# A change to a kernel

A Trainium2 kernel in raw Bass. Each change is traced through the code before it is run; then its result is given, and at the end why.

## The inputs

From the reference program:

~~~python
kernel_name = 'mk_seq_postln_d2_jaxref_r4_a4c859'
~~~

The reference program's inputs, by name, type and shape:

~~~text
L0_attn_x: float32 [2, 2048, 256]
L0_attn_q_w: float32 [256, 256]
L0_attn_k_w: float32 [256, 256]
L0_attn_v_w: float32 [256, 256]
L0_attn_o_w: float32 [256, 256]
L0_ffn_w_freq_real: float32 [256, 256]
L0_ffn_w_freq_imag: float32 [256, 256]
L0_ffn_bias: float32 [256]
L1_attn_w_qkv: float32 [256, 1536]
L1_attn_b_qkv: float32 [1536]
L1_attn_w_fc: float32 [512, 256]
L1_attn_b_fc: float32 [256]
L1_attn_gamma: float32 [256]
L1_attn_beta: float32 [256]
L1_ffn_centroids: float32 [8, 256]
L1_ffn_ln_g: float32 [8, 256]
L1_ffn_ln_b: float32 [8, 256]
L1_ffn_w1: float32 [8, 256, 1024]
L1_ffn_b1: float32 [8, 1024]
L1_ffn_w2: float32 [8, 1024, 256]
L1_ffn_b2: float32 [8, 256]
~~~

## The kernel

This version passes the check below. Parts that the changes do not touch are left out, as marked.

~~~python
from contextlib import ExitStack
import functools
import numpy as np
import concourse.bass as bass
from concourse import mybir
F32 = mybir.dt.float32
BF16 = mybir.dt.bfloat16
I32 = mybir.dt.int32
ALU = mybir.AluOpType
ACTF = mybir.ActivationFunctionType
X = mybir.AxisListType.X
P = 128
BATCHES, LENGTH, D = 2, 2048, 256
TOKENS = BATCHES * LENGTH
KC = D // P
BLOCKS = TOKENS // P
TILE = 512
BPT = TILE // P
TILES = TOKENS // TILE
HEADS, HD = 16, 16
GH = 4
GROUPS = HEADS // GH
BPB = LENGTH // P
QT = LENGTH // TILE
EXTRA = 32
TERMS = [(0, 0), (0, 1), (0, 2), (1, 0), (1, 1), (2, 0)]
MAX_ROWS = (1, 3, 5)
H1, DX = 8, 64
PAIRS = H1 * DX // P
EXPERTS, FF = 8, 1024
FC = FF // P
SLOT_TILES = BLOCKS + EXPERTS - 1
ROW = D + 2
MASKED = -1e30
GRAM_STEP = 2
FOLD_LAG = 3
FOLD_PULL, ROUTE_PULL = 1, 2
TURN_LAG = 6
PULL_A, PULL_B = 3, 1.7
NO_TOKEN = 1 << 20
REGION = TOKENS + P
SMALL = 8 + 32 + 64 + 40 + 40 + 8
ROWS_AHEAD, W1_AHEAD = 6, 3
class Signal:
    def __init__(self, nc, ctx, name, step=1):
        self.sem, self.step, self.n = ctx.enter_context(nc.semaphore(name)), step, 0
    def done(self, ins):
        ins.then_inc(self.sem, self.step)
        self.n += self.step
        return (self, self.n)
class Waits:
    def __init__(self):
        self.seen = {}
    def __call__(self, engine, *marks):
        need = {}
        for signal, n in [m for m in marks if m is not None]:
            need[signal] = max(n, need.get(signal, 0))
        for signal, n in need.items():
            if self.seen.get((id(engine), signal), 0) < n:
                engine.wait_ge(signal.sem, n)
                self.seen[(id(engine), signal)] = n
def program(nc, t, out):
    ctx = ExitStack()
    with ctx:
        pe, act, dve, pool, sp = nc.tensor, nc.scalar, nc.vector, nc.gpsimd, nc.sync
        wait = Waits()
        def signal(name, step=1):
            return Signal(nc, ctx, name, step)
        def sb(name, shape, dt=F32):
            return ctx.enter_context(nc.sbuf_tensor(name, shape, dt))
        by_pe, by_act, by_dve, by_pool = (signal(n) for n in ("by_pe", "by_act", "by_dve", "by_pool"))
        OPS = 2 * GH * LENGTH * 2
        PRING = 2 * GH
        VBYTES = BLOCKS * HEADS * (HD + 1) * 4
        big = sb("big", [P, (3 * OPS + PRING * 4096 + VBYTES) // 4])
        def carve(at, shape, dt=F32, parts=P):
            size = 2 if dt == BF16 else 4
            n = int(np.prod(shape))
            assert at % 4 == 0 and at + n * size <= 3 * OPS + PRING * 4096 + VBYTES
            v = big[0:parts, at // 4:(at + n * size) // 4]
            if dt != F32:
                v = v.bitcast(dt)
            if len(shape) > 1:
                names = " ".join(f"a{i}" for i in range(len(shape)))
                v = v.rearrange(f"p ({names}) -> p {names}", **{f"a{i}": s for i, s in enumerate(shape)})
            return v
        AT_P, AT_V = 3 * OPS, 3 * OPS + PRING * 4096
# ... lines 88 to 109 left out
        pair = [ctx.enter_context(nc.psum_tensor(f"pair{i}", [P, 2 * TILE], F32)) for i in range(2)]
        single = [ctx.enter_context(nc.psum_tensor(f"single{i}", [P, TILE], F32)) for i in range(4)]
        bank = [pair[0][:, 0:TILE], pair[0][:, TILE:], pair[1][:, 0:TILE], pair[1][:, TILE:]] + \
               [s[:, :] for s in single]
        split_dram = nc.dram_tensor("split_dram", [2, 3, D, TOKENS], BF16).ap()
        routed_dram = nc.dram_tensor("routed_dram", [EXPERTS * REGION + P, ROW], F32).ap()
        def load(dst, src, name, engine=sp):
            s = signal(name, 16)
            return s.done(engine.dma_start(dst, src))
        x_view = t["L0_attn_x"].rearrange("b (n p) d -> p (b n) d", p=P)
# ... lines 120 to 122 left out
        AT_A = 2 * OPS
# ... lines 124 to 128 left out
        AT_SPEC = OPS
# ... lines 130 to 153 left out
        PROJECT_BANKS = (2, 3, 7)
# ... lines 155 to 205 left out
        def project_tile(tile):
# ... lines 207 to 210 left out
            for side, scale in ((0, 1.0 / np.sqrt(HD)), (1, 1.0)):
                for m in range(KC):
# ... lines 213 to 228 left out
                    middle = by_act.done(act.activation(parts[s][:, 1, :], rest[s][:, :], ACTF.Copy))
                    wait(pool, middle)
                    low = by_pool.done(pool.tensor_tensor(parts[s][:, 2, :], rest[s][:, :], parts[s][:, 1, :],
                                                          ALU.subtract))
                    wait(sp, low)
                    part_free[s] = store_sig[s].done(sp.dma_start(
                        split_dram[side, :, m * P:(m + 1) * P, cols].rearrange("a p n -> p a n"), parts[s][:, :, :]))
# ... lines 236 to 258 left out
        def load_operands(u):
            b, g = units[u]
            s = u % 3
            chunk = g * GH * HD // P
            first_tile = b * LENGTH // TILE
            wait(sp, *[stored[side, chunk, first_tile + i] for side in range(2) for i in range(LENGTH // TILE)])
            if u < 3:
                if s == 1:
                    wait(sp, spectral_ready)
                if s == 2:
                    wait(sp, projected_at[TILES - 1], *part_free, v_ready[TILES - 1], part_last, padded)
                sp_src = t["c_key_rows"].bitcast(BF16)
                for h in range(GH):
                    op_sig[s].done(sp.dma_start(k_op[s][0:EXTRA, h, :], sp_src))
            else:
                wait(sp, op_free[s])
            op_sig[s].done(sp.dma_start(q_op[s][0:EXTRA, :, :, :], t["c_query_rows"].bitcast(BF16)[:, g, :, :, :]))
            for i, (q_part, k_part) in enumerate(TERMS):
                rows = slice(EXTRA + i * HD, EXTRA + (i + 1) * HD)
                q_src, k_src = (split_dram[side, part, g * GH * HD:(g + 1) * GH * HD, b * LENGTH:(b + 1) * LENGTH]
                                .rearrange("(h r) n -> r h n", h=GH) for side, part in ((0, q_part), (1, k_part)))
                op_sig[s].done(sp.dma_start(k_op[s][rows, :, :], k_src))
                for qt in range(QT):
                    op_ready[u] = op_sig[s].done(sp.dma_start(q_op[s][rows, qt, :, :],
                                                              q_src[:, :, qt * TILE:(qt + 1) * TILE]))
        ring_free = [None] * 3
        ring_at = 0
        def ring():
            nonlocal ring_at
            i = ring_at % 3
            ring_at += 1
            wait(pe, ring_free[i])
            return 4 + i, i
# ... lines 292 to 298 left out
        def max_chunks(u):
# ... lines 300 to 302 left out
            for qt in range(QT):
                pm = part_max[n_max % 2]
                reduced = None
                for r in range(BPT):
                    qb = qt * BPT + r
                    left = (r + 1) * P
                    per = max(1, TILE // left)
                    pieces = [([h], c, TILE) for h in range(GH) for c in range(qt)]
                    pieces += [(list(range(h, h + per)), qt, left) for h in range(0, GH, per)] if per in (1, 2, 4) \
                        else [([h], qt, left) for h in range(GH)]
                    for heads, c, width in pieces:
                        b, i = ring()
                        wait(pe, op_ready[u], masks_in, identb_in)
                        for n, h in enumerate(heads):
                            mm = pe.matmul(bank[b][:, n * width:(n + 1) * width],
                                           q_op[s][:, qt, h, r * P:(r + 1) * P],
                                           k_op[s][:, h, c * TILE:c * TILE + width], start=True, stop=True)
                            if c == qt:
                                mm = pe.matmul(bank[b][:, (n + 1) * width - P:(n + 1) * width], ident_b[:, :],
# ... lines 322 to 324 left out
                        reduced = ring_free[i] = by_dve.done(dve.tensor_reduce(
                            pm[:, r, heads[0]:heads[0] + len(heads), c],
                            bank[b][:, 0:len(heads) * width].rearrange("p (h n) -> p h n", n=width), X, ALU.max))
                        for n in [n for n, (at, _) in enumerate(later) if at <= ring_at][::-1]:
                            later.pop(n)[1]()
                        yield
# ... lines 331 to 336 left out
                wait(dve, negated)
                wait(pool, negated, parts_read[m])
                high = by_pool.done(pool.tensor_copy(mp[:, 0, :], neg_max[:, :]))
                wait(pool, high)
                rested = by_pool.done(pool.tensor_tensor(max_rest[:, :], neg_max[:, :], mp[:, 0, :], ALU.subtract))
                wait(pool, rested)
                middle = by_pool.done(pool.tensor_copy(mp[:, 1, :], max_rest[:, :]))
                wait(pool, middle)
                low = last_low = by_pool.done(pool.tensor_tensor(mp[:, 2, :], max_rest[:, :], mp[:, 1, :],
                                                                 ALU.subtract))
                later.append((ring_at + TURN_LAG, functools.partial(send_maxima, u, qt, m, low)))
        def send_maxima(u, qt, m, low):
# ... lines 349 to 355 left out
            copied = ring_free[i] = by_dve.done(dve.tensor_copy(max_t[m][:, :], bank[b].bitcast(BF16)[0:n, 0:P]))
            wait(sp, copied)
            for a, row in enumerate(MAX_ROWS):
                dst = q_op[u % 3][row:row + 1, qt, :, :].rearrange("o h n -> o (h n)")
                sent = max_sig[m].done(sp.dma_start(dst, max_t[m][a * GH * BPT:(a + 1) * GH * BPT, :]))
            max_rows_in[u, qt] = max_t_free[m] = sent
        pair_free = [None, None]
# ... lines 363 to 367 left out
        last_normalized = None
        normalized = {}
        def pairs_of(qt):
            out = [[(2 * i, 0, 0), (2 * i + 1, 0, TILE)] for i in range(2 * qt)]
            k = qt * BPT
            return out + [[(k, 0, 0), (k + 1, P, TILE)], [(k + 2, 2 * P, 2 * P), (k + 3, 3 * P, TILE)]]
        def pull(source, n):
            for _ in range(n):
                if next(source, StopIteration) is StopIteration:
                    return
        def products(job):
            nonlocal sums_free
            u, qt, pieces, tiles, exps, first, last = job
            b, g = units[u]
            if first:
                wait(pe, sums_free)
            for n, (kb, q0, at) in enumerate(pieces):
                wait(pe, *exps)
                for h in range(GH):
                    mm = pe.matmul(sums[32 * h:32 * h + HD + 1, q0:TILE], v_aug[:, b * BPB + kb, g * GH + h, :],
                                   p_ring[tiles[h]][:, at:at + TILE - q0], start=(first and n == 0),
                                   stop=(last and n == 1), skip_group_check=True)
                done = by_pe.done(mm)
                if n == 1:
                    for i in tiles:
                        p_free[i] = done
                    if last:
                        finish_tile(u, qt, done)
                yield
        def finish_tile(u, qt, summed):
            nonlocal sums_free, n_acc
            b, g = units[u]
            a = n_acc % 2
            n_acc += 1
            wait(act, summed, acc_free[a])
            sums_free = copied = by_act.done(act.activation(acc_t[a][:, :], sums, ACTF.Copy))
            put_off.append([3, functools.partial(divide_tile, u, qt, a, copied)])
        def divide_tile(u, qt, a, copied):
# ... lines 406 to 417 left out
            dst = tok[:, blk:blk + BPT, g * GH * HD:(g + 1) * GH * HD].rearrange("p r (h n) -> p r h n", h=GH)
            normalized[u, qt] = last_normalized = ring_free[i] = by_dve.done(dve.tensor_tensor(
                dst, view[:, :, :, 0:HD], recip_l[:, :, :].unsqueeze(3).broadcast_to([P, BPT, GH, HD]), ALU.mult))
        def all_max_chunks():
            for u in range(len(units)):
                yield from max_chunks(u)
            while later:
                later.pop(0)[1]()
        def run_put_off(force=False):
            for entry in list(put_off):
                entry[0] -= 1
                if force or entry[0] <= 0:
                    put_off.remove(entry)
                    entry[1]()
        for tile in range(QT):
            for _ in project_tile(tile):
                pass
        load_operands(0)
        spectral_ready = fold_spectral()
        load_operands(1)
        ahead = all_max_chunks()
        for tile in range(QT, TILES):
            for _ in project_tile(tile):
                pull(ahead, PULL_A)
        wait(sp, pad_set)
        padded = load(routed_dram[EXPERTS * REGION:, :], pad_row, "padded")
        load_operands(2)
        wait(dve, bank_free[7])
        sums_free = by_dve.done(dve.memset(sums, 0.0))
        for i in range(PRING):
            p_free[i] = v_ready[TILES - 1]
        for b in range(4):
            wait(pe, bank_free[b])
        waiting, put_off = None, []
        owed = 0.0
        for u in range(len(units)):
            s = u % 3
            for qt in range(QT):
                while (u, qt) not in max_rows_in:
                    pull(ahead, 1)
                pairs = pairs_of(qt)
                for n_pairs, pieces in enumerate(pairs):
                    lo, hi = pieces[0][2], pieces[1][2] + TILE - pieces[1][1]
                    work = products(waiting) if waiting else iter(())
                    tiles, exps = [], []
                    for h in range(GH):
                        ps = n_pair % 2
                        n_pair += 1
                        wait(pe, pair_free[ps], max_rows_in[u, qt])
                        for kb, q0, at in pieces:
                            mm = pe.matmul(pair[ps][:, at:at + TILE - q0], k_op[s][:, h, kb * P:(kb + 1) * P],
                                           q_op[s][:, qt, h, q0:TILE], start=True, stop=True)
                            if kb >= qt * BPT:
                                mm = pe.matmul(pair[ps][:, at:at + P], ident_b[:, :], masks[:, 0, :],
                                               start=False, stop=True, skip_group_check=True)
                        scored = by_pe.done(mm)
                        pt = n_p % PRING
                        n_p += 1
                        wait(act, scored, p_free[pt])
                        pair_free[ps] = by_act.done(act.activation(p_ring[pt][:, lo:hi], pair[ps][:, lo:hi], ACTF.Exp))
                        tiles.append(pt)
                        exps.append(pair_free[ps])
                        owed += PULL_B
                        while owed >= 1:
                            if max_unit <= u + 1:
                                pull(ahead, 1)
                            owed -= 1
                        run_put_off()
                        if h % 2:
                            pull(work, 1)
                    pull(work, 10)
                    waiting = (u, qt, pieces, tiles, exps, n_pairs == 0, n_pairs == len(pairs) - 1)
            op_free[s] = scored
            if u + 3 < len(units):
                load_operands(u + 3)
        pull(products(waiting), 10)
        run_put_off(True)
        attention_done = normalized[len(units) - 1, QT - 1]
        by_pe_last = acc_free[(n_acc - 1) % 2]
        small = sb("small", [P, SMALL])
        spectral_bias = sb("spectral_bias", [P, D])
        fc_bias = sb("fc_bias", [1, D])
        columns = sb("columns", [P, 2 * EXPERTS * KC + EXPERTS * FC])
        cent_t = sb("cent_t", [P, KC, EXPERTS])
        tile_expert = sb("tile_expert", [1, 40], I32)
        position = sb("position", [P, BLOCKS], I32)
        tile_row = sb("tile_row", [1, 40], I32)
        pad_at = sb("pad_at", [1, EXPERTS], I32)
        scores1_stat = sb("scores1_stat", [P, 3, PAIRS])
        shift = sb("shift", [P, 2, BPT])
        W_BYTES = EXPERTS * KC * FF * 4
        w1 = carve(0, [EXPERTS, KC, FF])
        w2 = carve(W_BYTES, [EXPERTS, FC, D])
        AT_X = AT_P - W_BYTES // EXPERTS
        EARLY = (AT_X - W_BYTES) * EXPERTS // W_BYTES
        attn1 = carve(AT_X, [PAIRS, P])
        attn1_t = carve(AT_X + 2048, [PAIRS, P])
        bv_wide = carve(AT_X + 4096, [PAIRS, P])
        staged = carve(AT_X + 6144, [P])
        wqk = carve(AT_P, [KC, 2 * H1 * DX])
        wfc = carve(AT_P + 8192, [PAIRS, D])
        folded_fc = carve(AT_P + 12288, [PAIRS, D])
        wv = carve(AT_P + 16384, [KC, H1 * DX])
        gram_k_row = carve(AT_P + 20480, [H1 * DX], parts=1)
        gram_k = carve(AT_P + 22528, [KC, H1 * DX])
        gram = carve(AT_P + 26624, [KC, D + 1])
        turned_x = [carve(AT_V + i * 4096, [KC, TILE]) for i in range(2)]
        ow = carve(AT_V + 8192, [KC, D])
        gamma = carve(AT_V + 8192, [D])
        beta = carve(AT_V + 9216, [D])
        channel = [carve(AT_V + 10240 + b * 2048, [KC, D]) for b in range(BATCHES)]
        pad_tile = carve(AT_V + 10240, [ROW])
        res = [carve(AT_V + 14336 + i * 4096, [BPT, D]) for i in range(2)]
        wv_t = carve(AT_V + 22528, [PAIRS, D])
        bq = carve(AT_V + 26624, [H1 * DX], parts=1)
        bk_wide = carve(AT_V + 28672, [H1 * DX])
        b2_all = carve(AT_V + VBYTES - 8192, [EXPERTS, D])
        channel_bias = [acc_t[1][:, b * D:(b + 1) * D] for b in range(BATCHES)]
        scratch = acc_t[0]
        before = scratch[:, 344:344 + P]
        wait(sp, attention_done, by_pe_last)
        wait(act, attention_done, by_pe_last)
        ow_in = load(ow[:, :, :], t["L0_attn_o_w"].rearrange("(c p) n -> p c n", p=P), "ow_in", act)
        res_sig = [signal(f"res_in{i}", 16) for i in range(2)]
        res_in = {}
        def load_x(g):
            res_in[g] = res_sig[g % 2].done(sp.dma_start(res[g % 2][:, :, :], x_view[:, g * BPT:(g + 1) * BPT, :]))
        load_x(0)
        load_x(1)
        bias_in = load(spectral_bias[:, :], t["L0_ffn_bias"].unsqueeze(0).broadcast_to([P, D]), "bias_in", act)
        stage_in = signal("stage_in", 16)
        n_g, n_f = EXPERTS * KC, EXPERTS * FC
        rows = 0
        for src in (t["L1_ffn_ln_g"].rearrange("e (c p) -> (e c) p", p=P),
                    t["L1_ffn_ln_b"].rearrange("e (c p) -> (e c) p", p=P),
                    t["L1_ffn_b1"].rearrange("e (c p) -> (e c) p", p=P),
                    t["L1_ffn_centroids"].rearrange("e (c p) -> (e c) p", p=P),
                    t["L1_attn_b_qkv"][2 * H1 * DX:].rearrange("(a p) -> a p", p=P)):
            params_in = stage_in.done(act.dma_start(staged[rows:rows + src.shape[0], :], src))
            rows += src.shape[0]
        n_staged = rows
        ch_in = signal("channel_in", 16)
        w_qkv1 = t["L1_attn_w_qkv"].rearrange("(c p) n -> p c n", p=P)
        b_qkv1 = t["L1_attn_b_qkv"].unsqueeze(0)
        ch_in.done(act.dma_start(wv[:, :, :], w_qkv1[:, :, 2 * H1 * DX:]))
        ch_in.done(act.dma_start(wqk[:, :, :], w_qkv1[:, :, 0:2 * H1 * DX]))
        ch_in.done(act.dma_start(wfc[:, :, :], t["L1_attn_w_fc"].rearrange("(h e) n -> e h n", e=P)))
        ch_in.done(act.dma_start(bq, b_qkv1[:, 0:H1 * DX]))
        ch_in.done(act.dma_start(bk_wide, b_qkv1[:, H1 * DX:2 * H1 * DX].broadcast_to([P, H1 * DX])))
        ch_in.done(act.dma_start(fc_bias[:, :], t["L1_attn_b_fc"].unsqueeze(0)))
        ch_in.done(act.dma_start(before, t["c_before"]))
        channel_in = ch_in.done(act.dma_start(small[:, :], t["c_small"]))
        w_sig = signal("experts_in", 16)
        w2_view = t["L1_ffn_w2"].rearrange("e (c p) n -> p e c n", p=P)
        def load_experts(first):
            mark = None
            if first:
                for e in range(EXPERTS):
                    mark = w_sig.done(sp.dma_start(w1[:, e, :, :],
                                                   t["L1_ffn_w1"][e].rearrange("(c p) f -> p c f", p=P)))
            for e in range(EARLY) if first else range(EARLY, EXPERTS):
                mark = w_sig.done(sp.dma_start(w2[:, e, :, :], w2_view[:, e, :, :]))
            return mark
        TURN_BANKS, PRODUCT_BANKS, ROUTE_BANK, FOLD_BANKS = (0, 1), (2, 3, 4), 5, (6, 7)
# ... lines 582 to 585 left out
        def product_bank():
            nonlocal n_mult
            n_mult += 1
            return PRODUCT_BANKS[n_mult % len(PRODUCT_BANKS)]
        def turn(g, ready):
# ... lines 591 to 594 left out
            for c, b in enumerate(TURN_BANKS):
# ... lines 596 to 599 left out
                wait(act, turned, turn_free[slot])
                bank_free[b] = by_act.done(act.activation(turned_x[slot][:, c, :], bank[b], ACTF.Copy))
            return slot, bank_free[TURN_BANKS[1]]
        def multiply(turned, weight, *ready):
            slot, copied = turned
            banks = [product_bank() for _ in range(2)]
            wait(pe, copied, *ready)
            marks = []
            for half, b in enumerate(banks):
                wait(pe, bank_free[b])
                for j in range(2):
                    r = 2 * half + j
                    for c in range(KC):
                        mm = pe.matmul(bank[b][:, j * D:(j + 1) * D], turned_x[slot][:, c, r * P:(r + 1) * P],
                                       weight[:, c, :], start=(c == 0), stop=(c == KC - 1))
                marks.append(by_pe.done(mm))
            turn_free[slot] = marks[-1]
            return banks, marks
        def add_to(dst, banks, summed, addend, *ready):
            for half, b in enumerate(banks):
                wait(dve, summed[half], *ready)
                bank_free[b] = by_dve.done(dve.tensor_tensor(
                    dst[:, 2 * half:2 * half + 2, :], bank[b].rearrange("p (j n) -> p j n", j=2), addend(half), ALU.add))
            return bank_free[banks[1]]
# ... lines 624 to 637 left out
        def norm_end(begun, srcs, dsts, engine):
# ... lines 639 to 643 left out
            if engine is dve:
                for r in range(n):
                    mark = by_dve.done(dve.tensor_scalar(dsts[r], srcs[r], moments[:, m, r, 0:1], rstd[:, m, r:r + 1],
                                                         ALU.subtract, ALU.mult))
                return mark
            shifted = by_dve.done(dve.scalar_tensor_tensor(shift[:, m, 0:n], moments[:, m, 0:n, 0], -1.0,
                                                           rstd[:, m, 0:n], ALU.mult, ALU.mult))
            wait(act, shifted)
            for r in range(n):
                mark = by_act.done(act.activation(dsts[r], srcs[r], ACTF.Identity, bias=shift[:, m, r:r + 1],
# ... lines 654 to 656 left out
        def norm_later(rows, eps, ready, then):
            begun_norms.append((norm_begin(rows, eps, ready), rows, then))
        def end_norms(left):
            while len(begun_norms) > left:
                begun, rows, then = begun_norms.pop(0)
                then(norm_end(begun, rows, rows, act))
        def group_of(g):
            return tok[:, g * BPT:(g + 1) * BPT, 0:D]
        def blocks(g):
            return [tok[:, g * BPT + r, 0:D] for r in range(BPT)]
# ... lines 667 to 669 left out
        class OutputProjection:
            def __init__(self, g):
                self.g = g
            def turn(self):
                self.turned = turn(self.g, attention_done)
            def rest(self):
                g = self.g
                banks, summed = multiply(self.turned, ow, ow_in)
                added = add_to(group_of(g), banks, summed, lambda h: res[g % 2][:, 2 * h:2 * h + 2, :], res_in[g])
                if g + 2 < TILES:
                    wait(sp, added)
                    load_x(g + 2)
                res_free[g % 2] = added
                norm_later(blocks(g), 0, added, lambda mark: x1_done.update({g: mark}))
        class SpectralMap:
            def __init__(self, g):
                self.g = g
            def turn(self):
                if self.g not in x1_done:
                    end_norms(0)
                self.turned = turn(self.g, x1_done[self.g])
            def rest(self):
                g = self.g
                banks, summed = multiply(self.turned, spectral, spectral_ready)
                added = add_to(group_of(g), banks, summed,
                               lambda h: spectral_bias[:, :].unsqueeze(1).broadcast_to([P, 2, D]), bias_in, x1_done[g])
                norm_later(blocks(g), 0, added, lambda mark: (x2_done.update({g: mark}), x2_job.update({g: n_job})))
        class ChannelMap:
            def __init__(self, g):
                self.g, self.batch = g, g * TILE // LENGTH
            def turn(self):
                if self.g not in x2_done:
                    end_norms(0)
                if self.batch not in channel_ready:
                    pull(folds, 10 ** 6, lambda: self.batch in channel_ready)
                self.turned = turn(self.g, x2_done[self.g])
            def rest(self):
                g, y = self.g, res[self.g % 2]
                banks, summed = multiply(self.turned, channel[self.batch], channel_ready[self.batch])
                added = add_to(y, banks, summed,
                               lambda h: channel_bias[self.batch].unsqueeze(1).broadcast_to([P, 2, D]), res_free[g % 2])
                wait(pool, summed[1], gram_read[self.batch], norm_params_in)
                self.shifted = by_pool.done(pool.tensor_tensor(group_of(g), group_of(g), beta.unsqueeze(1)
                                                               .broadcast_to([P, BPT, D]), ALU.add))
                norm_later([y[:, r, :] for r in range(BPT)], 1, added, self.scale)
            def scale(self, normed):
                y = res[self.g % 2]
                wait(pool, normed)
                self.scaled = by_pool.done(pool.tensor_tensor(y[:, :, :], y[:, :, :], gamma.unsqueeze(1)
                                                              .broadcast_to([P, BPT, D]), ALU.mult))
        class SecondNorm:
            def __init__(self, first):
                self.first = first
            def rest(self):
                g = self.first.g
                wait(dve, self.first.scaled, self.first.shifted)
                res_free[g % 2] = added = by_dve.done(dve.tensor_tensor(group_of(g), group_of(g), res[g % 2][:, :, :],
                                                                        ALU.add))
                norm_later(blocks(g), 0, added, lambda mark: x3_done.update({g: mark}))
        class Affinities:
            def __init__(self, g):
                self.g = g
            def turn(self):
                if self.g not in x3_done:
                    end_norms(0)
                self.turned = turn(self.g, x3_done[self.g])
            def rest(self):
                slot, copied = self.turned
                b = product_bank()
                wait(pe, copied, bank_free[b], cent_set)
                for r in range(BPT):
                    for c in range(KC):
                        mm = pe.matmul(bank[b][:, r * EXPERTS:(r + 1) * EXPERTS],
                                       turned_x[slot][:, c, r * P:(r + 1) * P], cent_t[:, c, :],
                                       start=(c == 0), stop=(c == KC - 1))
                turn_free[slot] = multiplied = by_pe.done(mm)
                place = places[self.g % 2]
                wait(dve, multiplied, placed.get(self.g - 2))
                affine[self.g] = bank_free[b] = by_dve.done(dve.tensor_copy(
                    place.affinity[:, :, :].rearrange("p b e -> p (b e)"), bank[b][:, 0:BPT * EXPERTS]))
        affine, placed = {}, {}
        cent_set = columns_set = None
        def prepare_parameters():
            nonlocal cent_set, columns_set
            b = FOLD_BANKS[0]
            wait(pe, params_in, bank_free[b])
            turned = by_pe.done(pe.transpose(bank[b][:, 0:n_staged], staged[0:n_staged, :], ident[0:n_staged, 0:n_staged]))
            wait(dve, turned)
            o = 2 * n_g + n_f
# ... lines 759 to 761 left out
            bank_free[b] = by_dve.done(dve.tensor_copy(
                bv_wide[:, :, :], bank[b][:, o + n_g:o + n_g + PAIRS].unsqueeze(2).broadcast_to([P, PAIRS, P])))
            fold_ready.append(bank_free[b])
            fold_ready.append(by_pool.done(pool.memset(attn1[:, :, :], 0.0)))
            yield
        fold_ready = []
# ... lines 768 to 783 left out
        def fold_channel(batch):
# ... lines 785 to 806 left out
            for m, b in ((KC, b0), (0, b1), (1, b0)):
# ... lines 808 to 813 left out
                gram_k_marks.append(by_dve.done(dve.scalar_tensor_tensor(
                    gram_k[:, m, :] if m < KC else gram_k_row, bk_wide[0:rows, :],
                    gram[:, m, D:D + 1] if m < KC else float(LENGTH), bank[b][0:rows, :], ALU.mult, ALU.add)))
                yield
            wait(pe, *gram_k_marks)
# ... lines 819 to 826 left out
            def each(fn, *ready):
                wait(dve, *ready)
                for rows in halves:
                    mark = by_dve.done(fn(rows, bank[b1][rows, :].rearrange("p (h n) -> p h n", h=PAIRS)[:, :, rows],
                                          attn1[rows, :, rows]))
                return mark
            def spread(rows, which):
                return scores1_stat[rows, which, :].unsqueeze(2).broadcast_to([DX, PAIRS, DX])
            most = each(lambda rows, src, dst: dve.tensor_reduce(scores1_stat[rows, 0, :], src, X, ALU.max), scored)
            below = each(lambda rows, src, dst: dve.tensor_tensor(dst, src, spread(rows, 0), ALU.subtract), most)
# ... lines 837 to 843 left out
            inverse = by_dve.done(dve.reciprocal(scores1_stat[:, 2, :], scores1_stat[:, 1, :]))
            attended = each(lambda rows, src, dst: dve.tensor_tensor(dst, dst, spread(rows, 2), ALU.mult), inverse)
            yield
            wait(pe, attended)
# ... lines 848 to 893 left out
        class Place:
            def __init__(self, at):
                n = BPT * EXPERTS
                self.affinity, self.equal, self.hot, self.place = (
                    scratch[:, at + i * n:at + (i + 1) * n].rearrange("p (b e) -> p b e", e=EXPERTS) for i in range(4))
                self.best, self.order, self.gate, self.row = (
                    scratch[:, at + 4 * n + i * BPT:at + 4 * n + (i + 1) * BPT] for i in range(4))
        places = [Place(i * 160) for i in range(2)]
        chosen = [scratch[:, 320 + i * EXPERTS:320 + (i + 1) * EXPERTS] for i in range(2)]
        chosen_g = scratch[:, 336:344]
        scatter = signal("scatter", 16)
        chosen_read = [None] * 2
        last = scattered = None
        def step(ins):
            nonlocal last
            last = by_dve.done(ins)
            wait(dve, last)
            return last
        def wide(ap, shape, axis):
            return ap.unsqueeze(axis).broadcast_to(shape)
        def route(g):
            nonlocal scattered
# ... lines 916 to 923 left out
            yield
            step(dve.tensor_tensor(w.equal, w.equal, wide(rank, shape, 1), ALU.mult))
            step(dve.tensor_reduce(w.order, w.equal, X, ALU.max))
            hot_set = step(dve.tensor_tensor(w.hot, wide(rank, shape, 1), wide(w.order, shape, 2), ALU.is_equal))
# ... lines 928 to 938 left out
            wait(dve, exped)
            step(dve.tensor_scalar(w.gate, w.gate, 1.0, 2.0, ALU.add, ALU.mult))
            wait(dve, gram_read[BATCHES - 1])
            gate_set = by_dve.done(dve.reciprocal(tok[:, group, D], w.gate))
            step(dve.tensor_reduce(chosen_g, w.hot.rearrange("p b e -> p e b"), X, ALU.add))
# ... lines 944 to 948 left out
            bank_free[b] = step(dve.tensor_tensor(w.place, counts, wide(region, shape, 1), ALU.add))
            step(dve.tensor_tensor(w.place, w.place, w.hot, ALU.mult))
            step(dve.tensor_reduce(w.row, w.place, X, ALU.add))
            placed[g] = step(dve.tensor_copy(position[:, group], w.row))
            wait(pool, placed[g], gate_set, numbered, x3_done[g])
            for blk in range(g * BPT, (g + 1) * BPT):
                scattered = scatter.done(pool.indirect_dma_start(
                    routed_dram, bass.IndirectOffsetOnAxis(ap=position[:, blk:blk + 1], axis=0), tok[:, blk, :], None))
            yield
        chosen_set = {0: by_dve.done(dve.memset(chosen[0], 0.0))}
        wait(dve, chosen_set[0])
        def all_routes():
            for g in range(TILES):
                while g not in affine:
                    yield
                yield from route(g)
        def pull(source, n, until=lambda: False):
            for _ in range(n):
                if until() or next(source, StopIteration) is StopIteration:
                    return
        def all_folds():
            yield from prepare_parameters()
            yield from prepare_values()
            for batch in range(BATCHES):
                yield from fold_channel(batch)
        jobs = []
# ... lines 975 to 986 left out
        turning[0].turn()
        n_turned = 1
        experts_early = experts_in = None
        for n, job in enumerate(jobs):
            n_job = n
            if not isinstance(job, SecondNorm):
                if n_turned < len(turning):
                    turning[n_turned].turn()
                    n_turned += 1
            pull(folds, FOLD_PULL)
            job.rest()
            if n == 4:
                experts_early = load_experts(True)
            if isinstance(job, OutputProjection) and job.g == TILES - 1:
                wait(act, turn_free[(n_turned - 1) % 2], turn_free[n_turned % 2])
                par_in = signal("norm_params_in", 16)
                par_in.done(act.dma_start(gamma, t["L1_attn_gamma"].unsqueeze(0).broadcast_to([P, D])))
                norm_params_in = par_in.done(act.dma_start(beta, t["L1_attn_beta"].unsqueeze(0).broadcast_to([P, D])))
            end_norms(1)
            pull(folds, FOLD_PULL)
            pull(routes, ROUTE_PULL)
            if isinstance(job, ChannelMap) and job.g == TILES // BATCHES:
                wait(pool, turn_free[0], turn_free[1])
                by_pool.done(pool.memset(pad_tile[:, 0:D + 1], 0.0))
                pad_tile_set = by_pool.done(pool.memset(pad_tile[:, D + 1:ROW].bitcast(I32), NO_TOKEN))
            if experts_in is None and BATCHES - 1 in channel_ready:
                wait(sp, channel_ready[BATCHES - 1])
                experts_in = load_experts(False)
                b2_in = load(b2_all[:, :, :], t["L1_ffn_b2"].unsqueeze(0).broadcast_to([P, EXPERTS, D]), "b2_in")
        pull(routes, 10 ** 6)
        final_f = [carve(AT_V + i * 1280, [40, EXPERTS]) for i in range(2)]
        used = carve(AT_V + 2560, [EXPERTS, 32])
        cross = carve(AT_V + 3584, [EXPERTS, EXPERTS])
        tiles_of, first_tile, count, weight, ends = (carve(AT_V + 3840 + i * 32, [EXPERTS]) for i in range(5))
        tile_f, row_f = (carve(AT_V + 4000 + i * 160, [40]) for i in range(2))
        wait(pe, chosen_set[TILES], bank_free[ROUTE_BANK])
        counted = by_pe.done(pe.matmul(bank[ROUTE_BANK][:, 0:EXPERTS], ones[:, :], chosen[TILES % 2], start=True, stop=True))
        wait(dve, counted, *turn_free)
        step(dve.tensor_copy(count, bank[ROUTE_BANK][:, 0:EXPERTS]))
        pads_set = step(dve.tensor_tensor(pad_at[:, :], count[0:1, :], region[0:1, :], ALU.add))
        pad_sig = [signal(f"pads{i}", 16) for i in range(2)]
        pads = [None, None]
        for e in range(EXPERTS):
            queue = (sp, act)[e % 2]
            wait(queue, pads_set, pad_tile_set)
            at = queue.value_load(pad_at[0:1, e:e + 1], min_val=e * REGION, max_val=e * REGION + TOKENS)
            pads[e % 2] = pad_sig[e % 2].done(queue.dma_start(routed_dram[bass.ds(at, P), :], pad_tile[:, :]))
        shape = [P, EXPERTS, 32]
        step(dve.tensor_tensor(used[:, :, :], wide(count, shape, 2), wide(k128, shape, 1), ALU.is_gt))
        step(dve.tensor_reduce(tiles_of, used[:, :, :], X, ALU.add))
        shape = [P, EXPERTS, EXPERTS]
        step(dve.tensor_tensor(cross[:, :, :], wide(tiles_of, shape, 1), earlier.rearrange("p (a b) -> p a b", a=EXPERTS),
                               ALU.mult))
        step(dve.tensor_reduce(first_tile, cross[:, :, :], X, ALU.add))
        step(dve.tensor_tensor(ends, tiles_of, first_tile, ALU.add))
        shape = [P, 40, EXPERTS]
        over, weighed = final_f
        step(dve.tensor_tensor(over[:, :, :], wide(ends, shape, 1), wide(numbers, shape, 2), ALU.is_le))
        step(dve.tensor_reduce(tile_f, over[:, :, :], X, ALU.add))
        expert_set = step(dve.tensor_scalar(tile_expert[:, :], tile_f[0:1, :], float(EXPERTS - 1), None, ALU.min))
        step(dve.tensor_scalar(weight, tiles_of, -float(P), float(REGION), ALU.mult, ALU.add))
        step(dve.tensor_tensor(weighed[:, :, :], over[:, :, :], wide(weight, shape, 1), ALU.mult))
        step(dve.tensor_reduce(row_f, weighed[:, :, :], X, ALU.add))
        step(dve.tensor_tensor(row_f, row_f, slot_row, ALU.add))
        rows_set = step(dve.tensor_scalar(tile_row[:, :], row_f[0:1, :], float(EXPERTS * REGION), None, ALU.min))
        at = AT_V
        xs = [carve(at + i * ROW * 4, [ROW]) for i in range(ROWS_AHEAD)]
        at += ROWS_AHEAD * ROW * 4
        xn = [carve(at + i * 1024, [D]) for i in range(2)]
        at += 2048
        xln_t = [carve(at + i * 1024, [KC, P]) for i in range(2)]
        at += 2048
        hidden_t = [carve(at + i * 4096, [FC, P]) for i in range(2)]
        at += 8192
        mixed = [carve(at + i * 1024, [D]) for i in range(2)]
        at += 2048
        final = [carve(at + i * 1024, [D]) for i in range(2)]
        at += 2048
        assert at <= AT_V + VBYTES - 8192
        tok_flat = tok[:, :, :].rearrange("p b n -> p (b n)")
        w1_now = [tok_flat[:, i * KC * FF:(i + 1) * KC * FF].rearrange("p (c f) -> p c f", c=KC) for i in range(W1_AHEAD)]
        out_rows = out.rearrange("b n d -> (b n) d")
        xs_sig = [signal(f"rows_in{i}", 16) for i in range(ROWS_AHEAD)]
        w1_sig = [signal(f"w1_now{i}", 16) for i in range(W1_AHEAD)]
        xs_in, w1_in, turned_at, hidt_at, hid_at, norm_at = {}, {}, {}, {}, {}, {}
        xs_free, w1_free, xln_free, hidt_free, final_free = ([rows_set] * ROWS_AHEAD, [None] * W1_AHEAD, [None] * 2, [None] * 2,
                                                             [None] * 2)
        for b in range(8):
            bank_free[b] = rows_set
        out_sig = [signal(f"out{i}", 16) for i in range(2)]
        regs = {}
        def expert(engine, name, i):
            if (name, i) not in regs:
                wait(engine, expert_set)
                regs[name, i] = engine.value_load(tile_expert[0:1, i:i + 1], min_val=0, max_val=EXPERTS - 1)
            return regs[name, i]
        def fetch(i):
            wait(sp, rows_set)
            at = sp.value_load(tile_row[0:1, i:i + 1], min_val=0, max_val=EXPERTS * REGION)
            wait(sp, scattered, padded, *pads, xs_free[i % ROWS_AHEAD])
            xs_in[i] = xs_sig[i % ROWS_AHEAD].done(sp.dma_start(xs[i % ROWS_AHEAD], routed_dram[bass.ds(at, P), :]))
        def fetch_w1(i):
            s = i % W1_AHEAD
            e = expert(sp, "sp", i)
            wait(sp, scattered, experts_early, experts_in, w1_free[s])
            w1_in[i] = w1_sig[s].done(sp.dma_start(
                w1_now[s][:, :, :].rearrange("p c f -> p (c f)"),
                w1[:, bass.ds(e, 1), :, :].rearrange("p a c f -> p (a c f)")))
        def normalise(i):
            rows = [xs[i % ROWS_AHEAD][:, 0:D]]
            norm_at[i] = norm_end(norm_begin(rows, 0, xs_in[i]), rows, [xn[i % 2]], dve)
        def turn_tile(i):
# ... lines 1099 to 1108 left out
            for c in range(KC):
                bank_free[b] = by_dve.done(dve.tensor_scalar(
                    xln_t[s][:, c, :], bank[b][:, c * P:(c + 1) * P], cols_g[:, c, bass.ds(e, 1)],
                    cols_b[:, c, bass.ds(e, 1)], ALU.mult, ALU.add))
            turned_at[i] = bank_free[b]
        def hide(i):
# ... lines 1115 to 1148 left out
        def unhide(i):
            s = i % 2
            b = 6 + s
            e = expert(pe, "pe", i)
            wait(pe, bank_free[b], *hidt_at[i], experts_in)
            for f in range(FC):
                mm = pe.matmul(bank[b][:, 0:D], hidden_t[s][:, f, :],
                               w2[:, bass.ds(e, 1), f, :].rearrange("p a n -> p (a n)"),
                               start=(f == 0), stop=(f == FC - 1))
            hidt_free[s] = by_pe.done(mm)
            return hidt_free[s]
        def finish(i, summed):
# ... lines 1161 to 1170 left out
            done = norm_end(norm_begin([mixed[s]], 2, added), [mixed[s]], [final[s]], dve)
            wait(pool, done)
            final_free[s] = xs_free[i % ROWS_AHEAD] = out_sig[s].done(pool.indirect_dma_start(
                out_rows, bass.IndirectOffsetOnAxis(ap=row[:, D + 1:D + 2].bitcast(I32), axis=0), final[s], None,
# ... lines 1175 to 1187 left out
        for i in range(SLOT_TILES):
# ... lines 1189 to 1203 left out
            if i + ROWS_AHEAD < SLOT_TILES:
                fetch(i + ROWS_AHEAD)
        wait(pool, *final_free)
        wait(sp, *final_free)
def bf16_bits(a):
    return (np.ascontiguousarray(a, np.float32).view(np.uint32) >> 16).astype(np.uint16)
def bf16_parts(a):
    out = []
    for _ in range(3):
        part = (np.asarray(a, np.float32).view(np.uint32) & np.uint32(0xFFFF0000)).view(np.float32)
        out.append(part)
        a = (np.asarray(a, np.float32) - part).astype(np.float32)
    return out
# ... lines 1217 to 1246 left out
def kernel(**inputs):
# ... lines 1248 to 1252 left out
    for name, a in {**inputs, **constants()}.items():
        arrays[f"in_{name}"] = a = _np.ascontiguousarray(a)
        t[name] = nc.dram_tensor(f"in_{name}", a.shape, mybir.dt.from_np(a.dtype), kind="ExternalInput").ap()
    out = nc.dram_tensor("out", (BATCHES, LENGTH, D), F32, kind="ExternalOutput").ap()
# ... lines 1257 to 1260 left out
~~~

## The check

Each version is built for the chip and then run in the instruction-level simulator with its race detector on. The run must end, and the outputs must be finite and agree with the reference within bounds. A version can fail by a data race, a semaphore race, a deadlock, NaN or inf, wrong values, a read of memory that it has not written, or a refusal by the build. The simulator fills memory that was never written with NaN and refuses most reads of bytes that still belong to an earlier tile.

## Change 1, to the kernel above

~~~diff
--- before.py
+++ after.py
@@ -448,6 +448,13 @@
             p_free[i] = v_ready[TILES - 1]
         for b in range(4):
             wait(pe, bank_free[b])
+        spectral_bias = sb("spectral_bias", [P, D])
+        ow = carve(AT_V + 4096, [KC, D])
+        res = [carve(AT_V + 6144 + i * 4096, [BPT, D]) for i in range(2)]
+        res_sig = [signal(f"res_in{i}", 16) for i in range(2)]
+        res_in = {}
+        def load_x(g):
+            res_in[g] = res_sig[g % 2].done(sp.dma_start(res[g % 2][:, :, :], x_view[:, g * BPT:(g + 1) * BPT, :]))
         waiting, put_off = None, []
         owed = 0.0
         for u in range(len(units)):
@@ -490,12 +497,17 @@
             op_free[s] = scored
             if u + 3 < len(units):
                 load_operands(u + 3)
+            if u == GROUPS + 1:
+                wait(sp, normalized[GROUPS - 1, QT - 1])
+                load_x(0)
+                load_x(1)
+                ow_in = load(ow[:, :, :], t["L0_attn_o_w"].rearrange("(c p) n -> p c n", p=P), "ow_in")
+                bias_in = load(spectral_bias[:, :], t["L0_ffn_bias"].unsqueeze(0).broadcast_to([P, D]), "bias_in")
         pull(products(waiting), 10)
         run_put_off(True)
         attention_done = normalized[len(units) - 1, QT - 1]
         by_pe_last = acc_free[(n_acc - 1) % 2]
         small = sb("small", [P, SMALL])
-        spectral_bias = sb("spectral_bias", [P, D])
         fc_bias = sb("fc_bias", [1, D])
         columns = sb("columns", [P, 2 * EXPERTS * KC + EXPERTS * FC])
         cent_t = sb("cent_t", [P, KC, EXPERTS])
@@ -521,13 +533,11 @@
         gram_k_row = carve(AT_P + 20480, [H1 * DX], parts=1)
         gram_k = carve(AT_P + 22528, [KC, H1 * DX])
         gram = carve(AT_P + 26624, [KC, D + 1])
-        turned_x = [carve(AT_V + i * 4096, [KC, TILE]) for i in range(2)]
-        ow = carve(AT_V + 8192, [KC, D])
-        gamma = carve(AT_V + 8192, [D])
-        beta = carve(AT_V + 9216, [D])
-        channel = [carve(AT_V + 10240 + b * 2048, [KC, D]) for b in range(BATCHES)]
-        pad_tile = carve(AT_V + 10240, [ROW])
-        res = [carve(AT_V + 14336 + i * 4096, [BPT, D]) for i in range(2)]
+        turned_x = [carve(AT_V + at, [KC, TILE]) for at in (0, 14336)]
+        gamma = carve(AT_V + 4096, [D])
+        beta = carve(AT_V + 5120, [D])
+        channel = [carve(AT_V + 18432 + b * 2048, [KC, D]) for b in range(BATCHES)]
+        pad_tile = carve(AT_V + 18432, [ROW])
         wv_t = carve(AT_V + 22528, [PAIRS, D])
         bq = carve(AT_V + 26624, [H1 * DX], parts=1)
         bk_wide = carve(AT_V + 28672, [H1 * DX])
@@ -537,14 +547,6 @@
         before = scratch[:, 344:344 + P]
         wait(sp, attention_done, by_pe_last)
         wait(act, attention_done, by_pe_last)
-        ow_in = load(ow[:, :, :], t["L0_attn_o_w"].rearrange("(c p) n -> p c n", p=P), "ow_in", act)
-        res_sig = [signal(f"res_in{i}", 16) for i in range(2)]
-        res_in = {}
-        def load_x(g):
-            res_in[g] = res_sig[g % 2].done(sp.dma_start(res[g % 2][:, :, :], x_view[:, g * BPT:(g + 1) * BPT, :]))
-        load_x(0)
-        load_x(1)
-        bias_in = load(spectral_bias[:, :], t["L0_ffn_bias"].unsqueeze(0).broadcast_to([P, D]), "bias_in", act)
         stage_in = signal("stage_in", 16)
         n_g, n_f = EXPERTS * KC, EXPERTS * FC
         rows = 0
@@ -713,16 +715,16 @@
                                                                .broadcast_to([P, BPT, D]), ALU.add))
                 norm_later([y[:, r, :] for r in range(BPT)], 1, added, self.scale)
             def scale(self, normed):
-                y = res[self.g % 2]
-                wait(pool, normed)
-                self.scaled = by_pool.done(pool.tensor_tensor(y[:, :, :], y[:, :, :], gamma.unsqueeze(1)
-                                                              .broadcast_to([P, BPT, D]), ALU.mult))
+                self.normed = normed
         class SecondNorm:
             def __init__(self, first):
                 self.first = first
             def rest(self):
                 g = self.first.g
-                wait(dve, self.first.scaled, self.first.shifted)
+                wait(dve, self.first.normed, norm_params_in)
+                scaled = by_dve.done(dve.tensor_tensor(res[g % 2][:, :, :], res[g % 2][:, :, :], gamma.unsqueeze(1)
+                                                       .broadcast_to([P, BPT, D]), ALU.mult))
+                wait(dve, scaled, self.first.shifted)
                 res_free[g % 2] = added = by_dve.done(dve.tensor_tensor(group_of(g), group_of(g), res[g % 2][:, :, :],
                                                                         ALU.add))
                 norm_later(blocks(g), 0, added, lambda mark: x3_done.update({g: mark}))
@@ -1017,8 +1019,8 @@
         final_f = [carve(AT_V + i * 1280, [40, EXPERTS]) for i in range(2)]
         used = carve(AT_V + 2560, [EXPERTS, 32])
         cross = carve(AT_V + 3584, [EXPERTS, EXPERTS])
-        tiles_of, first_tile, count, weight, ends = (carve(AT_V + 3840 + i * 32, [EXPERTS]) for i in range(5))
-        tile_f, row_f = (carve(AT_V + 4000 + i * 160, [40]) for i in range(2))
+        tiles_of, first_tile, count, weight, ends = (carve(AT_V + 14336 + i * 32, [EXPERTS]) for i in range(5))
+        tile_f, row_f = (carve(AT_V + 14496 + i * 160, [40]) for i in range(2))
         wait(pe, chosen_set[TILES], bank_free[ROUTE_BANK])
         counted = by_pe.done(pe.matmul(bank[ROUTE_BANK][:, 0:EXPERTS], ones[:, :], chosen[TILES % 2], start=True, stop=True))
         wait(dve, counted, *turn_free)
~~~

### Trace

1. The hunks, in order.
 - Before the unit loop: `spectral_bias`, `ow` (AT_V+4096), `res` (AT_V+6144, two of 4096 bytes), `res_sig`, `res_in` and `load_x` now come earlier.
 - End of unit loop, `u == GROUPS + 1`: sp waits on `normalized[GROUPS - 1, QT - 1]` and issues four loads.
 - The old `spectral_bias` allocation goes.
 - Carves: `turned_x` at 0 and 14336, `gamma` 4096, `beta` 5120, `channel` 18432 and 20480, `pad_tile` 18432.
 - The old loads on act and sp go.
 - `scale` only stores `self.normed`; `SecondNorm.rest` does the gamma product on dve.
 - Routing scratch: `tiles_of` and the rest at 14336, `tile_f`, `row_f` at 14496.

2. Which live bytes do the early loads overwrite? VBYTES = 32·16·17·4 = 34816. PE reads `v_aug[:, b * BPB + kb, g * GH + h, :]`, so a block takes 16·17·4 = 1088 bytes and batch 0 takes 16·1088 = 17408. The carve of `v_aug` is left out; its index order and the VBYTES formula fit block-major storage from AT_V. `ow` covers 4096..6144, `res` 6144..10240 and 10240..14336. All end below 17408, inside batch 0.

3. Are batch 0's readers finished? The list `units` is left out. `load_operands(0)` and `load_operands(1)` come after only the first QT = 4 tiles are projected, or nearly so, and each looks up `stored[side, chunk, first_tile + i]`. Batch 1 would need tiles 4..7, not yet stored. That fixes units 0 and 1 on batch 0, and `GROUPS` = 4 units per batch gives 0..3 on batch 0, 4..7 on batch 1.
 The last products of unit 3 are held in `waiting` and issued in the first pair of unit 4. There `finish_tile` runs, and its `put_off` entry with count 3 fires during later `run_put_off()` calls, still in unit 4. At the end of u = 5 the key (3, 3) exists, so there is no KeyError.

4. Does that mark cover every PE read? `finish_tile` does `wait(act, summed, ...)`, where `summed` is `by_pe.done(mm)` on the last matmul. act copies `sums`, `divide_tile` (partly left out) works on that copy, and the mark is the final dve product. The Trainium skill's TensorE page states that matmuls start and complete in program order, so earlier batch 0 reads are finished too. Then `wait(sp, normalized[GROUPS - 1, QT - 1])` precedes all four DMAs on sp. At u = 5, 6, 7 products read blocks 16..31, bytes 17408 upward. No overlap remains.

5. Can sp stall in a cycle? Its added wait names a dve instruction emitted one unit earlier. `load_operands(7)` was issued at the end of u = 4, and `u + 3 < len(units)` is false at u = 5. Later maxima DMAs on sp queue behind loads that need nothing from unit 6 or 7. The dve mark of unit 3 depends only on work already emitted. No cycle arises.

6. First trips of `OutputProjection`. For g = 0, `multiply(..., ow, ow_in)` makes PE wait for 16 on `ow_in`; `add_to` makes dve wait for `res_in[0]` = 16. Then `wait(sp, added)` and `load_x(2)` raise slot 0 to 32. For g = 5, `load_x(7)` brings slot 1 to 64; at g = 6 and 7 the test `g + 2 < TILES` is false. One DMA per semaphore is in flight. `bias_in` is still waited for in `SpectralMap.rest`. `spectral_bias` changes place in the allocation, not size.

7. The new map in bytes from AT_V: `turned_x[0]` 0..4096, `ow` or `gamma`/`beta` 4096..6144, `res` 6144..14336, `turned_x[1]` 14336..18432, `channel` 18432..22528, `wv_t` 22528..26624. They abut without overlap. `turned_x[1]` crosses 17408 into batch 1's values: is it written too soon? `wait(act, attention_done, by_pe_last)` precedes act's copies, and `attention_done` is unit 7's last normalized mark. The same bound holds for the `channel` area, since the folds work on data requested after those waits; the writing lines in `fold_channel` are left out.

8. `gamma` and `beta` replace `ow`. After the last `OutputProjection` rest, `wait(act, turn_free[...], turn_free[...])` covers both slots, the newer of them at or after the last `ow` matmul. `pad_tile`, 258·4 = 1032 bytes, lies in `channel[0]`. At ChannelMap g = 4, pool waits for both `turn_free` marks, including g = 4's own multiply, which follows g = 3's on PE. `channel[0]` is dead by then.

9. The moved gamma product. act normalises `res[g % 2]` in place and hands its mark to `scale`, which stores it before `SecondNorm.rest`, just as `scaled` had to exist before. dve does `wait(dve, self.first.normed, norm_params_in)`; the latter is 32 after both DMAs, so no partial count passes. The in-place product is legal for dve: SBUF operands, both starting at partition 0, fp32.
 Is the following read of the product safe? The skill's VectorE page warns that DRAIN does not order a same-engine read after write; `wait(dve, scaled, self.first.shifted)` supplies the semaphore. `shifted` still waits on pool for `norm_params_in`, covering beta. The removed `wait(pool, normed)` guarded only the removed pool instruction. The next writer of the slot, ChannelMap g + 2, waits on `res_free`, set by the add after the product.

10. Routing scratch. `final_f` ends at 2560, `used` at 3584, `cross` at 3840, within `turned_x[0]`. Five arrays of 32 bytes fill 14336..14496, `tile_f` and `row_f` 14496..14816, within `turned_x[1]`. `wait(dve, counted, *turn_free)` covers both slots before the first write. `pad_tile` at 18432..19464 is untouched.

11. Expert stage. `xs` spans 0..6192, `xn` to 8240, `xln_t` to 10288, `hidden_t` to 18480, `mixed` to 20528, `final` to 22576. `mixed[0]` and the end of `hidden_t[1]` overlap `pad_tile`, read by DMAs on sp and act. Could they be written while a pad DMA reads? `wait(sp, scattered, padded, *pads, ...)` stands before every row fetch, and the two marks cover all eight pad DMAs. `hidden_t` and `mixed` derive from the fetched row through `xs_in`. `xs` over gamma and beta waits for `rows_set`, after dve's last gamma read and after its wait on `shifted`. `hidden_t` over `tiles_of` and `row_f` also comes after `rows_set`.

12. Weighing. No certain fault and no possible one was found. The riskiest new access is the early DMA into `res` and `ow` over batch 0's values while attention still runs; it is closed by `wait(sp, normalized[GROUPS - 1, QT - 1])`. What stays open are unseen lines, among them the `v_aug` carve and the part of `divide_tile` that is left out. The forecast is that the version passes.

Verdict before the run: it passes the check (chance of passing: 90 in 100).

### Result

The version passed the check.

## Why change 1 passed

A near version failed with a data race:

~~~text
RaceCondition: Single-core race (core 0)
READ(big) without proper synchronization with prior op WRITE(big) that updates norm_params_in to 16, but this READ only waited on norm_params_in >= 0. The prior op is SDMA packets on HWDGE queue of Activation (qActDynamicHW) engines 0,1,2,3,4,5,6,7,8,9,10,11,12,13,14,15 (#23 on engine 0).
Prior Instruction I-13100 : ACT DMACopy wait:S[by_pe]>=2268 out=[dt.float32@big_set+33792:[[41472, 128], [1, 256]]] in=[dt.float32@in_L1_attn_gamma_set:[[0, 128], [1, 256]]] queue=qActDynamicHW mode=Copy oob_is_err=True cce_op=AluOpType.bypass single_packet=False ant_dge_precooked=True  update:S[norm_params_in]+=16
[cut]
~~~

From that version to this one:

~~~diff
--- before.py
+++ after.py
@@ -722,5 +722,5 @@
             def rest(self):
                 g = self.first.g
-                wait(dve, self.first.normed)
+                wait(dve, self.first.normed, norm_params_in)
                 scaled = by_dve.done(dve.tensor_tensor(res[g % 2][:, :, :], res[g % 2][:, :, :], gamma.unsqueeze(1)
                                                        .broadcast_to([P, BPT, D]), ALU.mult))
~~~

The `gamma` product moved from pool to dve. Before the move, pool had already executed `wait(pool, summed[1], gram_read[self.batch], norm_params_in)` for the beta addition, so the later pool product was ordered behind both parameter DMAs. That wait does nothing for dve's first `gamma` read, and `normed` marks act's normalisation, which does not read `gamma`. The line that keeps the moved read right is `wait(dve, self.first.normed, norm_params_in)`.

The near version differs only by lacking `norm_params_in` there. Its message names the `L1_attn_gamma` DMA as the writer of `big`, and a read that had waited only for `norm_params_in >= 0`. The printed offset 33792 is (131072 + 4096) / 4, which is `gamma = carve(AT_V + 4096, [D])`. The reader's instruction is cut; likely it is dve's product. The following `wait(dve, scaled, self.first.shifted)` comes after the `gamma` read, so it cannot order it.

The message supplies the rule: a read of bytes that a DMA on the Activation queue wrote needs a wait tied to that write. The DMA page adds that only the full increment means landed data; here the mark is 32 for two DMAs of 16.

The other large risk, early loads into `ow` and `res`, is held by `wait(sp, normalized[GROUPS - 1, QT - 1])`. A version without that wait was not run.

The trace in hindsight. The forecast was right. Step 9 decided the point that the near run breaks: it names `wait(dve, self.first.normed, norm_params_in)` and the total of 32. Step 12 ranked the early DMA into `res` and `ow` as riskiest instead; steps 2 to 4 close that one. Step 2 rested on the unseen `v_aug` carve, step 3 inferred `units`, step 4 leaned on the partly unseen `divide_tile`, and step 7 on unseen lines of `fold_channel`. The pass settles, for the simulator, that these reported no race or wrong value; it proves nothing about the chip.

To carry over. When an operation moves to another engine, list every mark the old engine had already waited for, including waits placed at an earlier instruction, and check that the new engine waits, itself or through the mark of an engine that has waited, for each operand's DMA before the moved read.
